# A change to a kernel

A Trainium2 kernel in raw Bass. Each change is traced through the code before it is run; then its result is given, and at the end why.

## The inputs

The reference program's inputs, by name, type and shape:

~~~text
x: float32 [4, 256, 256]
ctx_512: float32 [4, 256, 64]
L0_xattn_W0: float32 [8, 64, 32]
L0_xattn_a_self0: float32 [8, 32]
L0_xattn_a_neigh0: float32 [8, 32]
L0_xattn_b0: float32 [8, 32]
L0_xattn_W1: float32 [8, 256, 32]
L0_xattn_a_self1: float32 [8, 32]
L0_xattn_a_neigh1: float32 [8, 32]
L0_xattn_b1: float32 [8, 32]
L0_ffn_w_router: float32 [256, 8]
L0_ffn_w_gate: float32 [8, 256, 512]
L0_ffn_w_up: float32 [8, 256, 512]
L0_ffn_w_down: float32 [8, 512, 256]
L1_xattn_Wq: float32 [64, 64]
L1_xattn_Wk: float32 [64, 64]
L1_xattn_gamma_raw: float32 []
L1_ffn_ln1_w: float32 [256]
L1_ffn_ln2_w: float32 [256]
L1_ffn_Wq: float32 [256, 4096]
L1_ffn_Wk: float32 [256, 512]
L1_ffn_Wv: float32 [256, 512]
L1_ffn_Wo: float32 [4096, 256]
L1_ffn_Wr: float32 [256, 32]
L1_ffn_expert_bias: float32 [32]
L1_ffn_Wg: float32 [32, 256, 128]
L1_ffn_Wu: float32 [32, 256, 128]
L1_ffn_Wd: float32 [32, 128, 256]
L1_ffn_Wsg: float32 [256, 128]
L1_ffn_Wsu: float32 [256, 128]
L1_ffn_Wsd: float32 [128, 256]
~~~

## The kernel

This version passes the check below. Parts that the changes do not touch are left out, as marked.

~~~python
from contextlib import ExitStack
import numpy as np
import concourse.bass as bass
from concourse import mybir
P = 128
B, N, D = 4, 256, 256
T = B * N // P
NT = N // P
HC = D // P
FC = 64
GH, GO = 8, 32
E0, I0, K0 = 8, 512, 2
# ... lines 13 to 18 left out
NEG = 0.2
ROW = 32
TR = ROW + 2 * GH
QUAD = 4
PAD = 16
RING = 6
O_RING = 6
SLOTS = B * N * K0
# ... lines 27 to 41 left out
def bcast(ap, where, count):
    return ap.unsqueeze(where).to_broadcast(
        list(ap.shape[:where]) + [count] + list(ap.shape[where:]))
# ... lines 45 to 47 left out
    def link(self, ins):
        self.n += 1
        ins.then_inc(self.sem, 1)
        self.eng.wait_ge(self.sem, self.n)
# ... lines 52 to 65 left out
def build(nc, x, ctxT, W0, W1, a_self0, a_neigh0, a_self1, a_neigh1, b01,
          w_router, w_gate, w_up, w_down, WqT, WkT, gamma, ln1, ln2, Wq, Wk, Wv, Wo, Wr, ebias,
          Wg, Wu, Wd, ident_in, ind_in, rope_q, rope_k, causal_in, before_in, out):
    with ExitStack() as ctx:
# ... lines 70 to 73 left out
        bank = [ctx.enter_context(nc.psum_tensor(f"bank{i}", [P, 512], F32)) for i in range(8)]
        xs = sb("xs", [P, T, D])
        actT = sb("actT", [P, HC, B * N])
        norm = sb("norm", [P, T, D])
        kv = sb("kv", [P, 2, B * N])
        ident = sb("ident", [P, P])
# ... lines 80 to 111 left out
        w_tok = sb("w_tok", [P, K0, T])
        sig = kv[:].rearrange("p j n -> p (j n)").rearrange("p (t n) -> p t n", t=T)
        kT = kv[:, 0, :]
        vt = kv[:, 1, :].rearrange("p (t n) -> p t n", t=T)
        flat = lambda a: a[:].rearrange("p a n -> p (a n)")
        adj = flat(norm).rearrange("p (a u n) -> p a u n", a=B, u=NT)
        h1T = flat(actT).rearrange("p (a c n) -> p a c n", a=B, c=HC)
        feat = (rq, rk)
        avec1 = flat(kv)[:, 0:2 * D].rearrange("p (a n) -> p a n", a=2)
        wa_tmp1 = flat(kv)[:, 2 * D:6 * D].rearrange("p (a n) -> p a n", a=4)
        hgT = flat(norm)[:, 0:2 * I0].rearrange("p (a c n) -> p a c n", a=2, c=I0 // P)
        x1T = route[:].rearrange("p a t e -> p (a t e)")[:, 0:2 * HC * N].rearrange("p (a c n) -> p a c n", a=2, c=HC)
        early = ctx.enter_context(ExitStack())
        def sb_early(name, shape, dt=F32):
            return early.enter_context(nc.sbuf_tensor(name, shape, dt))
        first_use = early.enter_context(ExitStack())
        avec = first_use.enter_context(nc.sbuf_tensor("avec", [P, 2, D], F32))
        wa_tmp = first_use.enter_context(nc.sbuf_tensor("wa_tmp", [P, 2, D], F32))
        first_use.close()
        alpha = sb_early("alpha", [P, RING, 2 * N])
        rest = sb_early("rest", [P, 2 * N])
        ctx_all = sb_early("ctx_all", [FC, B * N])
        first_use = early.enter_context(ExitStack())
        qkT = first_use.enter_context(nc.sbuf_tensor("qkT", [FC, 2, B * N], F32))
        ind_f = first_use.enter_context(nc.sbuf_tensor("ind_f", [TR, GH, P + PAD], F32))
        first_use.close()
        alphaT = sb_early("alphaT", [P, 2, QUAD, NT, N])
        w0 = sb_early("w0", [FC, D])
        w1 = sb_early("w1", [P, HC, D])
        bT = sb_early("bT", [P, 2, HC])
        bT1 = sb_early("bT1", [P, 2, HC])
        wst0 = sb_early("wst0", [FC, TR])
        wst1 = sb_early("wst1", [P, HC, TR])
        ind = sb_early("ind", [TR, GH, P + PAD], F32R)
        st_parts = sb_early("st_parts", [TR, 2, N], F32R)
# ... lines 147 to 153 stand in the diff
        w_all = sb_early("w_all", [P, E0, 3, GU])
        early.close()
        wq_g = sb("wq_g", [P, HC, REP * HD])
        wk_g = sb("wk_g", [P, HC, HD])
        nought = sb("nought", [P, 2 * D], BF16)
        sparse = ctx.enter_context(ExitStack())
        def sb_sparse(name, shape, dt=F32):
            return sparse.enter_context(nc.sbuf_tensor(name, shape, dt))
        xg = sb_sparse("xg", [P, 3, D])
        xgT = sb_sparse("xgT", [P, 2, HC, P])
        gact = sb_sparse("gact", [P, 2, I0])
        hid = sb_sparse("hid", [P, 2, I0])
        yg = sb_sparse("yg", [P, 3, D])
        sb_sparse("ahead", [P, 2 * HC * (REP + 1) * HD])
        before = sb_sparse("before", [P, P + TILES])
        ones = sb_sparse("ones", [P, P])
        chosen = sb_sparse("chosen", [P, T, E0])
        spread = sb_sparse("spread", [P, 3, T, E0])
        pick = sb_sparse("pick", [P, T, E0])
        tally = sb_sparse("tally", [P, 4, E0])
        ends = sb_sparse("ends", [P, TILES, E0])
        owner = sb_sparse("owner", [P, TILES])
        w_at = sb_sparse("w_at", [P, TILES], I32)
        last = sb_sparse("last", [P, 2, T])
        sparse.close()
        actT_r = sb("actT_r", [P, 2, HC, B * N], F32R)
        parts = ctx.enter_context(ExitStack())
        def sb_parts(name, shape, dt=F32R):
            return parts.enter_context(nc.sbuf_tensor(name, shape, dt))
        gate_r = sb_parts("gate_r", [P, 2, 2, HC, I1])
        up_r = sb_parts("up_r", [P, 2, 2, HC, I1])
        down_r = sb_parts("down_r", [P, 2, 2, I1 // P, D])
        hidT = sb_parts("hidT", [P, 2, 2, I1 // P, 512])
        gate_0 = sb_parts("gate_0", [P, 2, HC, I1])
        up_0 = sb_parts("up_0", [P, 2, HC, I1])
# ... lines 189 to 193 left out
        swap = sb("swap", [P, 2, 512])
        o_ring = sb("o_ring", [P, O_RING, 2, N], F32R)
        gathered = ctx.enter_context(ExitStack())
        gathered.enter_context(nc.sbuf_tensor("first_wo", [P, 2, REP, D], F32))
        ytok = gathered.enter_context(nc.sbuf_tensor("ytok", [P, K0, T, D], F32))
        gathered.close()
        wo_r = sb("wo_r", [P, 2, 2, REP, D], F32R)
        rot_c = sb("rot_c", [P, 2, 512])
        rot_s = sb("rot_s", [P, 2, 512])
        qT = flat(norm).rearrange("p (a n) -> p a n", a=4)
        prob = sb("prob", [P, 4, 3 * P])
        pmin = sb("pmin", [P, 4, 2])
        psum_ = sb("psum_", [P, 4, 2])
        pinv = sb("pinv", [P, 4, 2])
        probT = sb("probT", [P, 2, 3 * P])
        norm2 = sb("norm2", [P, T // 2, D])
        ms = sb("ms", [P, T])
        rms = sb("rms", [P, T])
        wo_g = sb("wo_g", [P, REP, D])
        gate_w = sb("gate_w", [P, 2, HC, I1])
        up_w = sb("up_w", [P, 2, HC, I1])
        down_w = sb("down_w", [P, 2, I1 // P, D])
        x_rows = nc.dram_tensor("x_rows", (TILES * P, D), F32, kind="Internal").ap()
        y_rows = nc.dram_tensor("y_rows", (TILES * P, D), F32, kind="Internal").ap()
        S = {n: sem(n) for n in (
            "x_in", "ident_in", "const_in", "gat_in", "gat1_in", "sim_in", "w_all_in", "before_in",
            "zero_out", "xg_in0", "xg_in1", "xg_in2", "y_out0", "y_out1", "y_out2",
            *(f"tok_in{t}" for t in range(T)),
            "att_in", "wqk_in", "wv_in", "wo_in", "moe_in0", "moe_in1",
            "dve_held", "pe_held", "pool_held", "sp_held",
            "dve_chain", "pool_chain", "act_chain",
            "zero_done", "wa_done", "sd_done", "row_zeroed",
            "chosen_done", "count_ready", "slot_done", "owner_done", "rows_out",
            "xg_turned", "xgT_copied", "gate_ready", "up_ready", "gact_done", "hid_done",
            "hid_turned", "hgT_copied", "y_ready", "y_copied", "tok_added", "sig_kept", "sig_scaled", "gam_half", "rest_added", "tok_rms", "x3_rms", "tok_lead", "pow_base", "x3_mixed", "resid", "rest_scaled", "rest_blent",
# ... lines 229 to 235 stand in the diff
            "logit_ready", "rexp_done", "rmax_done", "sq_done", "ms_done", "rms_done", "norm2_done", "norm2T_ready", "x3_added",
            "gu1", "silu1", "hid1", "down1", "acc1", "whi1", "wlo1", "hidf1", "hidh1", "actT_hi", "actT_lo",
            "wqk_hi", "wqk_lo", "wo_hi", "wo_lo",
            "q_ready", "q_swapped", "q_taken", "q_sin", "q_rot",
            "s_ready", "s_shift", "p_exp", "p_inv", "p_norm", "pT_ready", "pT_copied",
            "o_ready", "o_high", "o_copied", "o_used", "wo_added", "nought_set",
            "out_done")}
        expert_in = {1: (S["moe_in0"], S["moe_in1"])}
        mix = {
            1: dict(E=E1 + 1, IC=I1 // P, scale=1.0, wt=wt1, gu=S["gu1"], silu=S["silu1"],
                    hid=S["hid1"], down=S["down1"], acc=S["acc1"], whi=S["whi1"], wlo=S["wlo1"],
                    hidf=S["hidf1"], hidh=S["hidh1"], src=(Wg, Wu, Wd)),
        }
        ROUNDS = 2 * B
        UNITS = GH
        QUADS = GH // QUAD
        ALL = ROUNDS * UNITS
        ALLQ = ROUNDS * QUADS
        LAST = ALL + 11
        def starts_in(k, lead):
            r, off = divmod(k + lead, UNITS)
            return r if off == 0 and 1 <= r < ROUNDS else None
        def quad_at(k, lag):
            j, off = divmod(k - lag - 9, QUAD)
            return j if off == 0 and 0 <= j < ALLQ else None
        def round_at(k, lag):
            r, off = divmod(k - lag, UNITS)
            return r if off == 0 and B <= r < ROUNDS else None
        def alphaT_copied(k):
            mine = [u for u in range(k + 1) if copied_by_dve(u) == copied_by_dve(k)]
            return S["alphaT_dve" if copied_by_dve(k) else "alphaT_act"], len(mine)
        def copied_by_dve(k):
            return k % 2 == 1
        Q_BANK, S_BANK, PT_BANK, O_BANK, W_BANK = bank[0:2], bank[2:4], bank[4], bank[5], bank[6:8]
# ... lines 270 to 294 left out
        def job_in(k, lag=0):
            n = next((n for n in range(BLOCKS * JOBS) if n // JOBS * BU + JOB_AT[n % JOBS] == k - lag), None)
            return None if n is None else (n, *divmod(n, JOBS))
# ... lines 298 to 312 left out
        def _(sp):
# ... lines 314 to 372 left out
            sp.wait_ge(S["x1_added"], B)
# ... lines 374 to 415 left out
        def _(pe):
# ... lines 417 to 429 left out
            def graph_attention():
                FEAT, MISC, ZB, PTB, OB = bank[0], bank[1], bank[2:4], bank[4:6], bank[6:8]
                pe.wait_ge(S["wa_done"], 1)
                def sources(r):
                    layer, b = divmod(r, B)
                    if layer == 0:
                        return 1, lambda c: ctx_all[:, b * N:b * N + N]
                    return HC, lambda c: h1T[:, b, c, :]
                def prep(r):
                    if r >= B:
                        pe.wait_ge(S["g_elu"], QUADS * (r - B + 1))
# ... lines 441 to 443 left out
                    for c in range(ks):
                        mm = pe.matmul(MISC[0:TR, 0:N], wst0[:] if r < B else wst1[:, c, :], src(c),
                                       start=c == 0, stop=c == ks - 1)
                    mm.then_inc(S["st_ready"], 1)
                def features(r, nt):
                    if nt == 0 and r >= 1:
                        pe.wait_ge(S["feat_copied"], r)
                    if nt == 0 and r >= B + 3:
                        pe.wait_ge(S["x1_added"], r - B - 2)
                    ks, src = sources(r)
                    for c in range(ks):
                        mm = pe.matmul(FEAT[:, nt * D:nt * D + D], src(c)[:, nt * P:nt * P + P],
                                       w0[:] if r < B else w1[:, c, :], start=c == 0, stop=c == ks - 1)
                    mm.then_inc(S["feat_ready"], 1)
                def edges(k):
                    r, h = divmod(k, UNITS)
                    if h == 0:
                        pe.wait_ge(S["st_copied"], 2 * r + 2)
                    if k >= 2:
                        pe.wait_ge(S["z_copied"], k - 1)
                    pe.matmul(ZB[k % 2].rearrange("p (u n) -> p u n", u=NT), ind[:, h, 0:P],
                              bcast(st_parts[:, r % 2, :], 1, NT), start=True, stop=False)
                    for nt in range(NT):
                        mm = pe.matmul(ZB[k % 2][:, nt * N:nt * N + N].rearrange("p (u n) -> p u n", n=PAD),
                                       st_parts[:, r % 2, nt * P:nt * P + P],
                                       bcast(ind[:, h, P:], 1, N // PAD), start=False, stop=nt == NT - 1)
                    mm.then_inc(S["z_ready"], 1)
                def turn(k):
                    pe.wait_ge(S["alpha_done"], k + 1)
                    if k >= 2:
                        pe.wait_ge(*alphaT_copied(k - 2))
                    for mc in range(NT):
                        for nt in range(NT):
                            mm = pe.transpose(PTB[k % 2][:, mc * N + nt * P:mc * N + nt * P + P],
                                              alpha[:, k % RING, nt * N + mc * P:nt * N + mc * P + P], ident[:])
                    mm.then_inc(S["alphaT_ready"], 1)
                def weigh(j):
                    r, c = divmod(j, QUADS)
                    for h4 in range(QUAD):
                        pe.wait_ge(*alphaT_copied(QUAD * j + h4))
                    if c == 0:
                        pe.wait_ge(S["feat_copied"], r + 1)
                    if j >= 2:
                        pe.wait_ge(S["g_norm"], j - 1)
                    for mc in range(NT):
                        for h4 in range(QUAD):
                            h = QUAD * c + h4
                            pe.matmul(OB[j % 2][h4 * GO:(h4 + 1) * GO, 0:N], feat[r % 2][:, mc, h * GO:(h + 1) * GO],
# ... lines 492 to 499 stand in the diff
                    pe.wait_ge(S["feat_copied"], min(r + 3, ROUNDS))
                    if r > B:
                        pe.wait_ge(S["x1_added"], r - B)
                    for nt in range(NT):
                        for c in range(HC):
                            mm = pe.transpose(FEAT[:, nt * D + c * P:nt * D + c * P + P],
                                              x1T[:, r % 2, c, nt * P:nt * P + P], ident[:])
                    mm.then_inc(S["x1_ready"], 1)
                prep(0)
                for nt in range(NT):
                    features(0, nt)
                for k in range(-1, LAST):
                    if (r := starts_in(k, 4)) is not None:
                        prep(r)
                    if 0 <= k - 4 < ALL:
                        turn(k - 4)
                    if 0 <= k + 1 < ALL:
                        edges(k + 1)
                    for nt in range(NT):
                        if (r := starts_in(k, 3 - nt)) is not None:
                            features(r, nt)
                    if (j := quad_at(k, 0)) is not None:
                        weigh(j)
                    if (r := round_at(k, 17)) is not None:
                        turn_x1(r)
            def turn_norm(which, w=None):
                for t in range(T + 2):
                    if t < T:
                        pe.wait_ge(S["norm_done"], which * T + t + 1)
                        if which * T + t >= 2:
                            pe.wait_ge(S["normT_copied"], which * T + t - 1)
                        for c in range(HC):
                            mm = pe.transpose(bank[t % 2][:, c * P:c * P + P], norm[:, t, c * P:c * P + P], ident[:])
                        mm.then_inc(S["normT_ready"], 1)
                    if w is not None and t >= 2:
# ... lines 535 to 539 left out
                if w is not None:
# ... lines 541 to 582 left out
            def turn2(t):
# ... lines 584 to 588 left out
                for c in range(HC):
                    mm = pe.transpose(turn2_bank(t)[:, c * P:c * P + P], norm2[:, t % 4, c * P:c * P + P], ident[:])
# ... lines 591 to 625 left out
            def sparse_mixture():
# ... lines 627 to 629 left out
                def turn_rows(j):
# ... lines 631 to 633 left out
                    for c in range(HC):
                        mm = pe.transpose(XB[:, j % 2 * D + c * P:j % 2 * D + c * P + P], xg[:, j % 3, c * P:c * P + P], ident[:])
# ... lines 636 to 652 left out
                def turn_hidden(j):
# ... lines 654 to 656 left out
                    for c in range(I0 // P):
                        mm = pe.transpose(HB[:, c * P:c * P + P], hid[:, j % 2, c * P:c * P + P], ident[:])
# ... lines 659 to 682 left out
            def symmetric():
                pe.wait_ge(S["sig_kept"], T)
                for t in range(T):
# ... lines 686 to 688 left out
                    for mt in range(NT):
                        mm = pe.transpose(bank[2 + t % 2][:, mt * P:mt * P + P],
                                          sig[:, b * NT + mt, nt * P:nt * P + P], ident[:])
                    mm.then_inc(S["aT_ready"], 1)
            def turn_rows_norm(t):
# ... lines 694 to 696 left out
                for c in range(HC):
                    mm = pe.transpose(turn_bank(t)[:, c * P:c * P + P], norm_rows(t)[:, c * P:c * P + P], ident[:])
                mm.then_inc(S["normT_ready"], 1)
            def attention():
# ... lines 701 to 741 left out
                def turn(u):
# ... lines 743 to 745 left out
                    for j in range(3):
                        mm = pe.transpose(PT_BANK[:, j * P:j * P + P], prob[:, u % 4, j * P:j * P + P], ident[:])
# ... lines 748 to 775 left out
                for k in range(FIRST, END):
# ... lines 777 to 780 left out
                    if (q := job_in(k)) is not None:
                        project(*q)
                    if k in (AU - 7, AU - 6):
                        turn2(2 * (k - AU + 7))
                        turn2(2 * (k - AU + 7) + 1)
                    if k == AU - 4:
                        logits(0)
                    if k in (AU - 1, AU + 1, AU + 3):
                        s = (k - AU + 1) // 2
                        gate_up(s, s)
                    if 0 <= k - 3 < AU:
                        weigh(k - 3)
                    if 0 <= k - 5 < AU:
                        project_out(k - 5)
                    for t in ROWS_AT.get(k, ()):
                        turn_rows_norm(t)
            pe.wait_ge(S["ident_in"], 16)
            graph_attention()
            pe.wait_ge(S["const_in"], 16 * 5)
            turn_norm(0, wr0)
            rank_slots()
            similarity()
            sparse_mixture()
            symmetric()
            for t in range(2):
                turn_rows_norm(t)
            attention()
            mixture()
        @block.scalar
        def _(act):
            chain = Chain(act, S["act_chain"])
            def roots(src, scale):
                act.activation(sd[:], src, ACT.Sqrt, bias=eps[:, 0:1], scale=scale).then_inc(S["sd_done"], 1)
            def graph_attention():
                FEAT, ZB, PTB = bank[0], bank[2:4], bank[4:6]
                def copy_z(k):
# ... lines 817 to 823 stand in the diff
                                   ).then_inc(S["feat_copied"], 1)
                def exps(k):
# ... lines 826 to 832 stand in the diff
                                             accum_out=row_sum[:, j % 2, nt, k % QUAD:k % QUAD + 1])
                    ins.then_inc(S["alpha_done"], 1)
                def copy_T(k):
                    act.wait_ge(S["alphaT_ready"], k + 1)
                    j = k // QUAD
                    if j >= 2:
                        act.wait_ge(S["av_done"], j - 1)
                    act.activation(alphaT[:, j % 2, k % QUAD].rearrange("p m n -> p (m n)"), PTB[k % 2][:],
                                   ACT.Copy).then_inc(S["alphaT_act"], 1)
                def exp_out(j):
                    layer, c = j // QUADS // B, j % QUADS
                    act.wait_ge(S["g_norm"], j + 1)
                    if j >= 1:
                        act.wait_ge(S["g_elu"], j)
                    act.activation(g_exp[:], g_out[:, j % 2, :], ACT.Exp, bias=bT[:, layer, c:c + 1]
                                   ).then_inc(S["g_exps"], 1)
                copy_features(0)
                for k in range(LAST):
                    if k < ALL:
                        copy_z(k)
                    if 0 <= k - 3 < ALL:
                        exps(k - 3)
                    if 0 <= k - 5 < ALL and not copied_by_dve(k - 5):
                        copy_T(k - 5)
                    if (j := quad_at(k, 1)) is not None:
                        exp_out(j)
                    if (r := starts_in(k, 1)) is not None:
                        copy_features(r)
            def high_parts(e, par):
                m = mix[1]
                act.wait_ge(expert_in[1][par], e * 24 + (48 - 24 * par))
                if isinstance(e, int) and e == 0:
                    act.wait_ge(S["q_ready"], BLOCKS * JOBS)
                if not isinstance(e, int) or e >= 3:
                    act.wait_ge(m["down"], e * 4 - 4)
                first = isinstance(e, int) and e in (0, 3)
                for w, r in ((gate_w[:, par], gate_0[:, 0] if first else gate_r[:, par, 0]),
                             (up_w[:, par], up_0[:, 0] if first else up_r[:, par, 0]),
                             (down_w[:, par], down_0[:, 0] if first else down_r[:, par, 0])):
                    act.activation(r, w, ACT.Copy).then_inc(m["whi"], 1)
            def gates(s, mod):
# ... lines 874 to 877 left out
                act.activation(silu[:, mod % 2, :], bank[mod % 2][:], ACT.Silu, scale=m["scale"]).then_inc(m["silu"], 1)
# ... lines 879 to 887 left out
            def squares(t):
# ... lines 889 to 891 left out
                act.activation(sq[:], xs[:, t, :], ACT.Square, scale=1.0 / 16, accum_out=ms[:, t:t + 1]
                               ).then_inc(S["sq_done"], 1)
            def scaled_rows(t):
# ... lines 895 to 897 left out
                act.activation(norm2[:, t % 4, :], xs[:, t, :], ACT.Copy, scale=rms[:, t:t + 1]).then_inc(S["norm2_done"], 1)
            def copy_rows2(t):
                act.wait_ge(S["norm2T_ready"], t // 2 * 2 + 2)
                for c in range(HC):
                    ins = act.activation(actT[:, c, t * P:t * P + P], turn2_bank(t)[:, c * P:c * P + P],
                                         ACT.Copy, scale=lnw[:, 1, c:c + 1])
                ins.then_inc(S["normT_copied"], 1)
            def exps_of_logits(half):
                act.wait_ge(S["logit_ready"], 2 + half)
                act.activation(route[:, 0, 4 * half:4 * half + 4, :], logit_bank(half), ACT.Exp, scale=-1.0
                               ).then_inc(S["rexp_done"], 1)
            def sparse_mixture():
                GB, XB, HB, YB = bank[0:2], bank[4], bank[5], bank[6:8]
                def copy_rows(j):
# ... lines 912 to 914 left out
                    act.activation(xgT[:, j % 2].rearrange("p c n -> p (c n)"), XB[:, j % 2 * D:j % 2 * D + D], ACT.Copy
                                   ).then_inc(S["xgT_copied"], 1)
                def gates(j):
# ... lines 918 to 920 left out
                    act.activation(gact[:, j % 2, :], GB[j % 2][:], ACT.Silu, scale=0.5).then_inc(S["gact_done"], 1)
                def copy_hidden(j):
# ... lines 923 to 925 left out
                    act.activation(hgT[:, j % 2].rearrange("p c n -> p (c n)"), HB[:], ACT.Copy).then_inc(S["hgT_copied"], 1)
                def copy_out(j):
# ... lines 928 to 930 left out
                    act.activation(yg[:, j % 3, :], YB[j % 2][:, 0:D], ACT.Copy).then_inc(S["y_copied"], 1)
# ... lines 932 to 941 left out
            def scaled_copy(which, t, src):
                act.wait_ge(S["normT_ready"], which * T + (t + 1 if t < 4 else t // 2 * 2 + 2))
                for c in range(HC):
                    ins = act.activation(actT[:, c, t * P:t * P + P], src[:, c * P:c * P + P],
                                         ACT.Copy, scale=lnw[:, which - 1, c:c + 1])
# ... lines 947 to 951 left out
            def roots_out(b):
# ... lines 953 to 955 left out
                act.activation(sd3[:, 1, sl], mv3[:, sl, 1], ACT.Sqrt, bias=eps[:, 1:2], scale=1.0 + EPS
                               ).then_inc(S["x3_sd"], 1)
            def high_weights(g, p):
# ... lines 959 to 963 left out
                act.activation(wqk_r[:, g % 2, 0, :, WQK_PARTS[p]], src, ACT.Copy).then_inc(S["wqk_hi"], 1)
            def attention():
                act.wait_ge(S["att_in"], 48)
                def swap_halves(n, blk, i):
# ... lines 968 to 973 left out
                    act.activation(swap[0:64, m % 2, :], Q_BANK[n % 2][64:P, :], ACT.Copy)
                    act.activation(swap[64:P, m % 2, :], Q_BANK[n % 2][0:64, :], ACT.Copy).then_inc(S["q_swapped"], 1)
                def high_outputs(g, p):
# ... lines 977 to 981 left out
                    act.activation(wo_r[:, g % 2, 0, 2 * p:2 * p + 2], wo_g[:, 2 * p:2 * p + 2], ACT.Copy
                                   ).then_inc(S["wo_hi"], 1)
                def exps(u):
                    act.wait_ge(S["s_shift"], u + 1)
                    for nt in range(NT):
                        ins = act.activation(prob[:, u % 4, nt * P:nt * P + (nt + 1) * P],
                                             prob[:, u % 4, nt * P:nt * P + (nt + 1) * P], ACT.Exp,
                                             bias=pmin[:, u % 4, nt:nt + 1], scale=-1.0,
                                             accum_out=psum_[:, u % 4, nt:nt + 1])
                    ins.then_inc(S["p_exp"], 1)
                def copy_T(u):
# ... lines 993 to 995 left out
                    act.activation(probT[:, u % 2, :], PT_BANK[:, 0:3 * P], ACT.Copy).then_inc(S["pT_copied"], 1)
                def high_out(u):
# ... lines 998 to 1000 left out
                    act.activation(o_ring[:, u % O_RING, 0, :], O_BANK[:, 0:N], ACT.Copy).then_inc(S["o_high"], 1)
                for k in range(FIRST, END):
                    if 0 <= k - 4 < AU:
                        high_out(k - 4)
                    if (q := job_in(k, 1)) is not None:
# ... lines 1006 to 1010 left out
                    if (part := wqk_part_in(k)) is not None:
                        high_weights(*part)
                    if (part := wo_part_in(k)) is not None:
# ... lines 1014 to 1029 left out
            def similarity():
                act.wait_ge(S["sim_in"], 48)
                act.activation(gam[:, 1:2], gam[:, 0:1], ACT.Sigmoid).then_inc(S["gam_done"], 1)
                for j in range(2):
                    for half in range(2):
                        act.wait_ge(S["qk_ready"], 2 * j + half + 1)
                        act.activation(qkT[:, j, 512 * half:512 * half + 512], bank[4 + 2 * j + half][0:FC, :], ACT.Copy
                                       ).then_inc(S["qk_copied"], 1)
                for t in range(T):
                    act.wait_ge(S["sim_ready"], t + 1)
                    act.activation(sim[:, t, :], bank[4 + t % 4][:, 0:N], ACT.Copy).then_inc(S["sim_copied"], 1)
                    act.wait_ge(S["sim_copied"], t + 1)
                    act.activation(sig[:, t, :], sim[:, t, :], ACT.Sigmoid, scale=1.0 / 16).then_inc(S["sig_done"], 1)
            act.dma_start(xs[:], x.rearrange("b (u p) c -> p (b u) c", p=P)).then_inc(S["x_in"], 16)
            act.dma_start(ident[:], ident_in).then_inc(S["ident_in"], 16)
            act.wait_ge(S["zero_done"], 1)
            act.wait_ge(S["rstd_done"], 1)
            roots(mv[:, :, 1], 1.0)
            graph_attention()
            act.wait_ge(S["rstd_done"], 2)
            roots(mv[:, :, 1], 1.0)
            act.wait_ge(S["rmax_done"], 1)
            act.activation(route[:, 0, :, 0:E0], route[:, 0, :, 0:E0], ACT.Exp).then_inc(S["rexp_done"], 1)
            for p in range(len(WQK_PARTS)):
                high_weights(0, p)
            similarity()
            sparse_mixture()
            for p in range(len(WQK_PARTS)):
                high_weights(1, p)
            roots_in(0)
            roots_out(0)
            roots_in(1)
            for t in range(NT):
                scaled_copy(1, t, turn_bank(t))
            roots_out(1)
            for t in range(NT, 2 * NT):
                scaled_copy(1, t, turn_bank(t))
            attention()
            mixture()
        @block.gpsimd
# ... lines 1070 to 1090 stand in the diff
            def low_parts(e, par=None):
                m = mix[1]
                first = isinstance(e, int) and e in (0, 3)
                par = e % 2 if isinstance(e, int) else par
                for j, (w, r) in enumerate(((gate_w[:, par], gate_0[:] if first else gate_r[:, par]),
                                            (up_w[:, par], up_0[:] if first else up_r[:, par]),
                                            (down_w[:, par], down_0[:] if first else down_r[:, par]))):
                    pool.wait_ge(m["whi"], e * 3 + (j + 1))
                    pool.tensor_tensor(r[:, 1], w, r[:, 0].bitcast(F32), ALU.subtract).then_inc(m["wlo"], 1)
            def later_low_parts():
                m = mix[1]
                low_parts(3)
                pairs = (m["E"] - 4) // 2
                with pool.Fori(0, pairs) as i:
                    for par in range(2):
                        low_parts(i * 2 + (4 + par), par)
                for e in range(4 + 2 * pairs, m["E"]):
                    low_parts(e)
            pool.wait_ge(S["zero_out"], 16 * TILES)
            pool.wait_ge(S["slot_done"], 1)
            for k in range(K0):
                for t in range(T):
                    pool.indirect_dma_start(
                        out=x_rows, out_offset=bass.IndirectOffsetOnAxis(ap=slot[:, k, t:t + 1], axis=0),
                        in_=norm[:, t, :], in_offset=None).then_inc(S["rows_out"], 16)
            def low_weights(g, p):
                n = len(WQK_PARTS) * g + p + 1
                src = wk_g[:] if p == 0 else wq_g[:, :, 2 * HD * (p - 1):2 * HD * p]
                pool.wait_ge(S["wqk_hi"], n)
                pool.tensor_tensor(wqk_r[:, g % 2, 1, :, WQK_PARTS[p]], src,
                                   wqk_r[:, g % 2, 0, :, WQK_PARTS[p]].bitcast(F32), ALU.subtract).then_inc(S["wqk_lo"], 1)
            def inverse_rms(p):
                sl = slice(2 * p, 2 * p + 2)
                pool.wait_ge(S["sq_done"], 2 * p + 2)
                pool.tensor_scalar(ms[:, sl], ms[:, sl], EPS, None, ALU.add).then_inc(S["ms_done"], 1)
# ... lines 1126 to 1131 left out
            def sines(n, blk, i):
# ... lines 1133 to 1139 left out
                pool.tensor_tensor(rot_s[:, m % 2].rearrange("p (b n) -> p b n", b=2),
                                   swap[:, m % 2].rearrange("p (b n) -> p b n", b=2),
                                   bcast(tab[:, 1, :], 1, 2), ALU.mult).then_inc(S["q_sin"], 1)
# ... lines 1143 to 1160 left out
            def inverse_root(dst, base, src, scale, eps_in, sem, n, m):
                pool.tensor_scalar(base, src, scale, eps_in, ALU.mult, ALU.add).then_inc(S["pow_base"], 1)
# ... lines 1163 to 1206 left out
            for k in range(FIRST, END):
                if (q := job_in(k, 1)) is not None:
# ... lines 1209 to 1211 left out
                if (part := wqk_part_in(k)) is not None:
                    low_weights(*part)
                if (part := wo_part_in(k)) is not None:
# ... lines 1215 to 1232 left out
        def _(dve):
# ... lines 1234 to 1241 left out
            def inverses(n):
                dve.wait_ge(S["sd_done"], n + 1)
                chain.link(dve.reciprocal(rstd[:], sd[:]))
# ... lines 1245 to 1256 left out
            def prepare_second():
# ... lines 1258 to 1263 left out
                chain.link(dve.tensor_scalar(bT1[:], bT[:], -1.0, None, ALU.add))
            def graph_attention():
                FEAT, MISC, PTB, OB = bank[0], bank[1], bank[4:6], bank[6:8]
                chain.link(dve.tensor_scalar(neg_rstd[:], rstd[:], -1.0, None, ALU.mult))
                def neighbours(b):
                    for nt in range(NT):
                        t = NT * b + nt
                        ins = dve.tensor_scalar(adj[:, b, nt, :], xs[:, t, :], mv[:, t, 0:1], neg_rstd[:, t:t + 1],
                                                ALU.subtract, ALU.mult)
                    ins.then_inc(S["adj_ready"], 1)
                def prep(r):
                    dve.wait_ge(S["st_ready"], r + 1)
                    dve.tensor_copy(st_parts[:, r % 2, :], MISC[0:TR, 0:N]).then_inc(S["st_copied"], 1)
                    dve.wait_ge(S["st_copied"], 2 * r + 1)
                    dve.tensor_tensor(st_parts[ROW:, r % 2, :], MISC[ROW:TR, 0:N], st_parts[ROW:, r % 2, :].bitcast(F32),
                                      ALU.subtract).then_inc(S["st_copied"], 1)
                def leak(k):
                    dve.wait_ge(S["z_copied"], k + 1)
                    dve.scalar_tensor_tensor(alpha[:, k % RING, :], alpha[:, k % RING, :], NEG, alpha[:, k % RING, :],
                                             ALU.mult, ALU.min).then_inc(S["z_dve"], 1)
                def edges(k):
                    r, h = divmod(k, UNITS)
                    dve.wait_ge(S["z_pool" if k % 2 else "z_dve"], k // 2 + 1)
                    if h == 0 and r < B:
                        dve.wait_ge(S["adj_bias"], r + 1)
                    for nt in range(NT):
                        ins = dve.tensor_tensor_reduce(
                            out=alpha[:, k % RING, nt * N:nt * N + N], in0=alpha[:, k % RING, nt * N:nt * N + N],
                            in1=adj[:, r % B, nt, :], scale=1.0, scalar=3.0e38, op0=ALU.add, op1=ALU.min,
                            accum_out=edge_min[:, k % RING, nt:nt + 1])
                    ins.then_inc(S["edge_done"], 1)
                def copy_T(k):
                    dve.wait_ge(S["alphaT_ready"], k + 1)
                    j = k // QUAD
                    if j >= 2:
                        dve.wait_ge(S["av_done"], j - 1)
                    dve.tensor_copy(alphaT[:, j % 2, k % QUAD].rearrange("p m n -> p (m n)"), PTB[k % 2][:]
# ... lines 1301 to 1319 stand in the diff
                    dve.wait_ge(S["g_max"], j + 1)
                    if r >= B + 2:
                        dve.wait_ge(S["x1_ready"], r - B - 1)
                    dst = h1T[:, r, c, :] if r < B else x1T[:, r % 2, c, :]
                    dve.scalar_tensor_tensor(dst, g_exp[:], 1.0, g_pos[:, j % 2, :],
                                             ALU.min, ALU.add).then_inc(S["g_elu"], 1)
                def add_x1(r):
                    b = r - B
                    rows = xs[:, NT * b:NT * b + NT, :].rearrange("p u c -> p (u c)")
                    dve.wait_ge(S["x1_ready"], b + 1)
                    dve.tensor_tensor(rows, FEAT[:], rows, ALU.add).then_inc(S["x1_added"], 1)
                neighbours(0)
                prep(0)
                prepare_second()
                for k in range(LAST):
                    if 0 <= k - 2 < ALL:
                        edges(k - 2)
                    if 0 <= k - 1 < ALL and (k - 1) % 2 == 0:
                        leak(k - 1)
                    if 0 <= k - 5 < ALL and copied_by_dve(k - 5):
                        copy_T(k - 5)
                    if (r := starts_in(k, 6)) is not None and r < B:
                        neighbours(r)
                    if (r := starts_in(k, 4)) is not None:
                        prep(r)
                    if (j := quad_at(k, -2)) is not None:
                        invert(j)
                    if (j := quad_at(k, 1)) is not None:
                        divide(j)
                    if (j := quad_at(k, 2)) is not None:
                        elu(j)
                    if (r := round_at(k, 18)) is not None:
                        add_x1(r)
                chain.restart()
                dve.wait_ge(S["x1_added"], B)
            def router0():
# ... lines 1356 to 1359 left out
                dve.tensor_tensor(R(0), logits, bcast(rcol[:, 0, :], 2, E0), ALU.subtract).then_inc(S["rmax_done"], 1)
                dve.wait_ge(S["rexp_done"], 1)
                chain.link(dve.tensor_reduce(rcol[:, 1, :], R(0), X, ALU.add))
                chain.link(dve.reciprocal(rcol[:, 2, :], rcol[:, 1, :]))
                chain.link(dve.memset(padded[:], -1.0))
                chain.link(dve.tensor_tensor(padded[:, :, 0:E0], R(0), bcast(rcol[:, 2, :], 2, E0), ALU.mult))
# ... lines 1366 to 1383 left out
                chain.link(dve.scalar_tensor_tensor(
                    place, bcast(start, 1, T), float(P), bank[3][:, 0:T * E0].rearrange("p (t e) -> p t e", t=T),
# ... lines 1386 to 1392 left out
                chain.link(dve.tensor_tensor(ends[:], bcast(before[:, P:P + TILES], 2, E0), bcast(end, 1, TILES), ALU.is_ge))
                chain.link(dve.tensor_reduce(owner[:], ends[:], X, ALU.add))
                dve.tensor_scalar(w_at[:], owner[:], float(E0 - 1), float(WROW), ALU.min, ALU.mult).then_inc(S["owner_done"], 1)
                for k, test in enumerate((ALU.is_equal, ALU.not_equal)):
                    chain.link(dve.tensor_tensor(pick[:], rank, bcast(last[:, 0, :], 2, E0), test))
                    chain.link(dve.tensor_tensor(pick[:], pick[:], weight, ALU.mult))
                    chain.link(dve.tensor_reduce(w_tok[:, k, :], pick[:], X, ALU.add))
            def router1(half, part):
                ts = slice(4 * half, 4 * half + 4)
                R = lambda j: route[:, j, ts, :]
                if part == 0:
                    dve.wait_ge(S["rexp_done"], 2 + half)
                    chain.link(dve.tensor_scalar(R(0), R(0), 1.0, None, ALU.add))
                    chain.link(dve.reciprocal(R(0), R(0)))
                    chain.link(dve.tensor_tensor(R(1), R(0), bcast(eb[:], 1, T // 2), ALU.add))
# ... lines 1408 to 1417 left out
                chain.link(dve.reciprocal(rcol[:, 1, ts], rcol[:, 0, ts]))
                dve.memset(wt1[:, E1, ts], 1.0)
                chain.link(dve.tensor_tensor(wt1[:, 0:E1, ts].rearrange("p e t -> p t e"), R(4),
                                             bcast(rcol[:, 1, ts], 2, E1), ALU.mult))
# ... lines 1422 to 1552 left out
            def mix_learned(b):
                sl, ts = tiles_of(b)
                if b < 2:
                    dve.wait_ge(S["tok_sd"], b + 1)
                    chain.link(dve.reciprocal(rstd[:, sl], sd[:, sl]))
# ... lines 1558 to 1573 left out
            def normalise_rows(b):
                sl, ts = tiles_of(b)
                dve.wait_ge(S["x3_sd"], b + 1)
                chain.link(dve.reciprocal(rstd3[:, :, sl], sd3[:, :, sl]))
# ... lines 1578 to 1597 left out
            def attention():
                dve.wait_ge(S["att_in"], 48)
                def cosines(n, blk, i):
# ... lines 1601 to 1613 left out
                    dve.tensor_tensor(rot_c[:, m % 2].rearrange("p (b n) -> p b n", b=2),
                                      Q_BANK[n % 2].rearrange("p (b n) -> p b n", b=2),
                                      bcast(tab[:, 0, :], 1, 2), ALU.mult).then_inc(S["q_taken"], 1)
# ... lines 1617 to 1632 left out
                def shift(u):
# ... lines 1634 to 1636 left out
                    for nt in range(NT):
                        ins = dve.tensor_tensor_reduce(
                            out=prob[:, u % 4, nt * P:nt * P + (nt + 1) * P],
                            in0=S_BANK[u % 2][:, nt * P:nt * P + (nt + 1) * P],
                            in1=causal[:, P - nt * P:2 * P], scale=1.0, scalar=3.0e38, op0=ALU.add, op1=ALU.min,
                            accum_out=pmin[:, u % 4, nt:nt + 1])
                    ins.then_inc(S["s_shift"], 1)
                def normalise(u):
                    dve.wait_ge(S["p_exp"], u + 1)
                    dve.reciprocal(pinv[:, u % 4, :], psum_[:, u % 4, :]).then_inc(S["p_inv"], 1)
# ... lines 1647 to 1667 left out
                for k in range(FIRST, END):
# ... lines 1669 to 1674 left out
                    if (q := job_in(k, 2)) is not None:
                        rotate(*q)
                    if (q := job_in(k, 1)) is not None:
# ... lines 1678 to 1714 left out
def kernel(**inputs):
# ... lines 1716 to 1728 left out
    before = np.zeros((P, P + TILES), np.float32)
# ... lines 1730 to 1757 left out
    args["out"] = nc.dram_tensor("out_0", (B, N, D), F32, kind="ExternalOutput").ap()
# ... lines 1759 to 1761 left out
~~~

## The check

Each version is built for the chip and then run in the instruction-level simulator with its race detector on. The run must end, and the outputs must be finite and agree with the reference within bounds. A version can fail by a data race, a semaphore race, a deadlock, NaN or inf, wrong values, a read of memory that it has not written, or a refusal by the build. The simulator fills memory that was never written with NaN and refuses most reads of bytes that still belong to an earlier tile. The race detector takes semaphore waits and drains, with what follows from them, as order. Queue order serves between TensorE's matmuls and transposes, except in the row-tile case below; on another engine it does not order a compute instruction's write after an earlier compute instruction's read, whatever the distance. It also counts as data races, when nothing orders them, two engines on one PSUM bank and 32-partition quadrant, reads included; two matmuls from different row tiles of one tiling mode into one bank and quadrant; and two Pool instructions in which different Q7 cores both read or both write the same 16 partitions, the cores being counted from each operand's start partition. A wait on an engine's compute instruction covers its earlier compute instructions. Most reads of SBUF or PSUM bytes last written under another tensor's name are refused, padding included.

## Change 1, to the kernel above

~~~diff
--- before.py
+++ after.py
@@ -147,7 +147,7 @@
         edge_min = sb_early("edge_min", [P, RING, 2])
         neg_rstd = sb_early("neg_rstd", [P, T])
         row_sum = sb_early("row_sum", [P, 2, NT, QUAD])
-        row_inv = sb_early("row_inv", [P, 2, NT, QUAD, GO])
+        slope = sb_early("slope", [P, 1])
         g_out = sb_early("g_out", [P, 2, N])
         g_exp = sb_early("g_exp", [P, N])
         g_pos = sb_early("g_pos", [P, 2, N])
@@ -229,7 +229,7 @@
             "qk_ready", "qk_copied", "sim_ready", "sim_copied", "sig_done", "gam_done",
             "st_ready", "feat_ready", "feat_copied", "st_copied", "adj_ready",
             "adj_bias", "z_ready", "z_copied", "z_rest", "z_pool", "z_dve", "edge_done", "alpha_done", "alphaT_ready",
-            "alphaT_act", "alphaT_dve", "row_inv", "av_done", "g_norm", "g_max", "g_exps", "g_elu",
+            "alphaT_act", "alphaT_dve", "row_inv", "slope_set", "av_done", "g_norm", "g_max", "g_exps", "g_elu",
             "x1_ready", "x1_added",
             "rstd_done", "norm_done", "normT_ready", "normT_copied",
             "aT_ready", "aT_used", "tok_var", "tok_sd", "x3_var", "x3_sd",
@@ -492,8 +492,7 @@
                                       alphaT[:, j % 2, h4, mc, :], start=mc == 0, stop=mc == NT - 1)
                     pe.wait_ge(S["row_inv"], j + 1)
                     for nt in range(NT):
-                        mm = pe.matmul(OB[j % 2][:, N + nt * P:N + nt * P + P],
-                                       row_inv[:, j % 2, nt].rearrange("p h o -> p (h o)"), ident[:], start=True, stop=True)
+                        mm = pe.transpose(OB[j % 2][:, N + nt * P:N + nt * P + P], bcast(row_sum[:, j % 2, nt], 2, GO), ident[:])
                     mm.then_inc(S["av_done"], 1)
                 def turn_x1(r):
                     pe.wait_ge(S["g_elu"], QUADS * (r + 1))
@@ -817,7 +816,7 @@
                     act.wait_ge(S["z_ready"], k + 1)
                     if k >= RING:
                         act.wait_ge(S["alphaT_ready"], k - RING + 1)
-                    act.activation(alpha[:, k % RING, :], ZB[k % 2][:], ACT.Copy, scale=NEG if k % 2 else 1.0).then_inc(S["z_copied"], 1)
+                    act.activation(alpha[:, k % RING, :], ZB[k % 2][:], ACT.Copy).then_inc(S["z_copied"], 1)
                 def copy_features(r):
                     act.wait_ge(S["feat_ready"], NT * (r + 1))
                     act.activation(feat[r % 2].rearrange("p u c -> p (u c)"), FEAT[:], ACT.Copy
@@ -826,7 +825,7 @@
                     act.wait_ge(S["edge_done"], k + 1)
                     j = k // QUAD
                     if j >= 2:
-                        act.wait_ge(S["row_inv"], j - 1)
+                        act.wait_ge(S["av_done"], j - 1)
                     for nt in range(NT):
                         ins = act.activation(alpha[:, k % RING, nt * N:nt * N + N], alpha[:, k % RING, nt * N:nt * N + N],
                                              ACT.Exp, bias=edge_min[:, k % RING, nt:nt + 1], scale=-1.0,
@@ -1070,21 +1069,30 @@
         def _(pool):
             chain = Chain(pool, S["pool_chain"])
             pool.memset(minus_half[:], -0.5)
+            pool.memset(slope[:], NEG).then_inc(S["slope_set"], 1)
             pool.memset(sq[:], 0.0).then_inc(S["row_zeroed"], 1)
             def bias(b):
                 pool.wait_ge(S["adj_ready"], b + 1)
                 both = adj[:, b].rearrange("p u n -> p (u n)")
                 pool.tensor_scalar(both, both, 1.0, MASK, ALU.add, ALU.mult).then_inc(S["adj_bias"], 1)
+            def positive(j):
+                layer, c = j // QUADS // B, j % QUADS
+                pool.wait_ge(S["g_norm"], j + 1)
+                pool.tensor_scalar(g_pos[:, j % 2, :], g_out[:, j % 2, :], bT1[:, layer, c:c + 1], -1.0,
+                                   ALU.add, ALU.max).then_inc(S["g_max"], 1)
             bias(0)
-            for k in range(ALL):
-                if k % 2:
+            pool.wait_ge(S["slope_set"], 1)
+            for k in range(LAST):
+                if (j := quad_at(k, 1)) is not None:
+                    positive(j)
+                if k < ALL and k % 2:
                     pool.wait_ge(S["z_copied"], k + 1)
                     if k >= 2:
                         pool.wait_ge(S["z_pool"], k // 2)
-                    pool.tensor_scalar(rest[:], alpha[:, k % RING, :], 1.0 / NEG - 1.0, 0.0, ALU.mult, ALU.min
+                    pool.tensor_tensor(rest[:], alpha[:, k % RING, :], slope[:].to_broadcast([P, 2 * N]), ALU.mult
                                        ).then_inc(S["z_rest"], 1)
                     pool.wait_ge(S["z_rest"], k // 2 + 1)
-                    pool.tensor_tensor(alpha[:, k % RING, :], alpha[:, k % RING, :], rest[:], ALU.add
+                    pool.tensor_tensor(alpha[:, k % RING, :], alpha[:, k % RING, :], rest[:], ALU.min
                                        ).then_inc(S["z_pool"], 1)
                 if (r := starts_in(k, 4)) is not None and r < B:
                     bias(r)
@@ -1301,19 +1309,12 @@
                                     ).then_inc(S["alphaT_dve"], 1)
                 def invert(j):
                     dve.wait_ge(S["alpha_done"], QUAD * j + QUAD)
-                    if j >= 2:
-                        dve.wait_ge(S["av_done"], j - 1)
-                    chain.link(dve.reciprocal(row_sum[:, j % 2], row_sum[:, j % 2]))
-                    dve.tensor_copy(row_inv[:, j % 2], bcast(row_sum[:, j % 2], 3, GO)).then_inc(S["row_inv"], 1)
+                    dve.reciprocal(row_sum[:, j % 2], row_sum[:, j % 2]).then_inc(S["row_inv"], 1)
                 def divide(j):
-                    layer, c = j // QUADS // B, j % QUADS
                     dve.wait_ge(S["av_done"], j + 1)
                     chain.link(dve.tensor_copy(g_pos[:, j % 2, :], OB[j % 2][:, N:2 * N]))
                     dve.tensor_tensor(g_out[:, j % 2, :], OB[j % 2][:, 0:N], g_pos[:, j % 2, :], ALU.mult
                                       ).then_inc(S["g_norm"], 1)
-                    dve.wait_ge(S["g_norm"], j + 1)
-                    dve.tensor_scalar(g_pos[:, j % 2, :], g_out[:, j % 2, :], bT1[:, layer, c:c + 1], -1.0,
-                                      ALU.add, ALU.max).then_inc(S["g_max"], 1)
                 def elu(j):
                     r, c = divmod(j, QUADS)
                     dve.wait_ge(S["g_exps"], j + 1)
~~~

### Trace

1. The hunks, in order.
 - SBUF: `row_inv` (2·2·4·32·4 = 2048 B) goes and `slope` [P, 1] comes. `g_out`, `g_exp`, `g_pos` and `w_all` move down.
 - Semaphore `slope_set` is added.
 - PE `weigh`: matmuls of `row_inv` become transposes of broadcast `row_sum` into `OB[j % 2]`, columns N to 2N.
 - ACT `copy_z`: scale is 1 for every k.
 - ACT `exps`: the wait on `row_inv` becomes one on `av_done`.
 - Pool: memset of `slope`; new `positive(j)`; loop runs to LAST; `rest` is a product with `slope`, then a min.
 - DVE `invert`: one in-place reciprocal; its `av_done` wait and the copy go. `divide`: the `g_max` part goes.

2. Space and aliases. Early tensors up to `row_sum` add up to: `alpha` 12288, `rest` 2048, `ctx_all` 4096, `alphaT` 16384, `w0` 1024, `w1` 2048, `bT` and `bT1` 32, `wst0` 192, `wst1` 384, `ind` 4608, `st_parts` 2048, `edge_min` 48, `neg_rstd` 32, `row_sum` 64, so 45296 B. With 5120 B for the g buffers, `w_all` starts near 50420 instead of 52464. Do the later tensors, reopened at the same base, reach it while it lives? REP and HD are left out. With HD = 128 (`swap` exchanges halves of 64) and REP = 4, `wq_g`, `wk_g` and `nought` take 6144, `xg` to `yg` 16384, `ahead` 10240. The rest of the sparse group takes about 3.6 KB with about 24 TILES, ending near 36.3 KB. With REP = 8 it would end near 48.6 KB, still below. `actT_r` ends at 22528, just where `ahead` starts, so the later placement hangs on the base and not on `w_all`. The upper end of `w_all` only shrinks. No new overlap is found, on assumed constants.

3. First writers. `slope` is a new name, near offset 45.3 KB, clear of the first-use tensors: `avec` and `wa_tmp` end at 4096, `qkT` and `ind_f` at 31232. `pool.memset(slope[:], NEG).then_inc(S["slope_set"], 1)` writes it and `pool.wait_ge(S["slope_set"], 1)` stands before the loop. Its last reader, at k = 63, signals `z_pool`, which leads through edges, exps, weigh, elu and x1 to `x1_added`, the count the printed SP line awaits. The semaphore list holds 151 names before and 152 after.

4. Pool arithmetic. Before, at odd k, alpha = 0.2a and rest = min(4·0.2a, 0). The sum was 0.2a for positive a and a for negative a. Now alpha = a, rest = 0.2a and the result is min(a, 0.2a): the same. It also equals DVE's `leak` at even k. Is the scale change matched everywhere? `leak` runs only for even k, whose scale was already 1. Yes.

5. Pool hazards. k = 1: waits `z_copied` 2, writes `rest`, waits `z_rest` 1, writes alpha, `z_pool` 1. k = 3: waits `z_pool` 1 before rewriting `rest`. k = 63: `z_pool` 31, then `z_rest` 32. The broadcast operand is an SBUF fp32 AP of shape [P, 512] with step 0, and all operands start at partition 0, so each Q7 core keeps its own 16 partitions. GpSimd touches no PSUM here: `g_out`, `g_pos` and `bT1` are SBUF.

6. `positive(j)`. `quad_at(k, 1)` gives k = 4j + 10: j = 0 at 10, j = 7 at 38, j = 15 at 70. LAST is 75, so all 16 run. Its inputs: `g_out` is signalled by `g_norm`. `bT1` was written by DVE in `prepare_second` with a chain link before any `g_norm`, so that wait covers it. Output `g_pos[j % 2]`: the DVE product that reads the old contents carries `g_norm` itself, so it is finished.

7. Can DVE at j + 2 overwrite `g_pos` or `g_out` too early? `elu(j)` waits `g_max` j + 1, so Pool is finished with both. The DVE read inside `elu(j)` needs more than queue order. `exp_out(j + 1)` waits `g_elu` j + 1, and `elu(j + 1)` on DVE, at k = 4j + 15, waits the `g_exps` it signals. `divide(j + 2)` comes at 4j + 18, behind that. ACT's read of `g_out` in `exp_out(j)` is covered by `g_exps`. The removed `g_norm` self-wait leaves no DVE reader uncovered. Closed.

8. `row_sum` reuse. Writers: ACT accumulators, then the DVE reciprocal; reader: the PE transposes. ACT for quad j now waits `av_done` j − 1, that is, transposes of quad j − 2 done. Those waited on `row_inv` j − 1, so the reciprocal of j − 2 is done too. j = 2: k = 8 waits `av_done` 1, slot 0 free. j = 15: waits 14, slot 1 free. DVE's `alpha_done` 4j + 4 covers all the quad's exps and inherits that order, so its dropped `av_done` wait is carried by ACT. `row_inv` is incremented once per quad and PE waits j + 1. No race.

9. Does the earlier ACT wait close a cycle? `exps(4j)` runs in ACT iteration 4j + 3 and needs `weigh(j - 2)`, in PE iteration 4j + 1. Before it PE needs `turn(4j - 3)`, from `exps(4j - 3)` in ACT iteration 4j, and edges(4j + 2), from `copy_z(4j)` in iteration 4j. `weigh(j - 2)` needs alphaT copies up to 4j − 5, in iteration 4j. It needs `invert(j - 2)` in DVE iteration 4j − 1, resting on `exps(4j - 5)` in ACT iteration 4j − 2. It needs `g_norm` j − 3, older. At j = 2: ACT 11 needs PE 9, which needs ACT 8. At j = 15: ACT 63, PE 61, ACT 60. No cycle.

10. Pool in the loop: could `positive(j)` hold back a z product that `divide(j)` needs? `divide(j)` is DVE iteration 4j + 10, behind edges(4j + 8); the last odd one before it, 4j + 7, is `z_pool` from Pool iteration 4j + 7. `divide` needs `av_done` from PE 4j + 9, needing ACT up to 4j + 8. Through edges(4j + 6), whose odd predecessors are ≤ 4j + 5, that is also behind Pool. Pool's next z product is at 4j + 11. `elu(j)` at 4j + 11 then finds `g_max`. `bias(r)` at k = 8r − 4 waits `adj_ready` from DVE iteration 8r − 6. No cycle.

11. PSUM. The transposes write `OB[j % 2]` after the weigh matmuls of the bank, whose groups are complete, so clearing written bits harms nothing. The next use, j + 2, waits `g_norm` j + 1, which is `divide(j)`; its copy was linked first. Queue order among PE instructions serves here, with full rows.

12. The new transpose operand. `row_sum[:, j % 2, nt]` is [P, 4]; `bcast(..., 2, GO)` gives [P, 4, 32] with inner step 0. Its 128 elements in order h, o put 1/sum of head h on partitions 32h to 32h + 31, which is what the `row_inv` matmul gave. The dtype is fp32 in and out, and a 4-byte transpose is outside the paired-slot rule of the Trainium skill's PSUM page. Partitions come from dim 0, later dims are element steps. Would the build want a flat 2-D operand? The printed `edges` gives matmul 3-D operands, stationary excepted; the Trainium skill does not say that a step of 0 is barred for this operand. A residual risk remains in the shape handling of `transpose`.

13. Weighing. No race, cycle, value change or unwritten read is found. The riskiest new access is ACT's accumulator write to `row_sum` against PE's transposed read, closed by `act.wait_ge(S["av_done"], j - 1)`. The remaining doubt is a refusal of the broadcast transpose operand. The forecast is a pass.

Verdict before the run: it passes the check (chance of passing: 82 in 100).

### Result

The version was refused by the build.

~~~text
AssertionError: matmul: the stationary operand (lhsT) lowers to [[16, 128], [1, 4], [0, 32]], which must be a [K, M] pattern with exactly one free dimension (got 3 dims including the partition dim); slice or rearrange lhsT so its free dims merge (the compiler back end: "RHS AP can only have one free dimension")
  line 415, in build: @block.tensor
  line 797, in _: graph_attention()
  line 521, in graph_attention: weigh(j)
  line 495, in weigh: mm = pe.transpose(OB[j % 2][:, N + nt * P:N + nt * P + P], bcast(row_sum[:, j % 2, nt], 2, GO), ident[:])
~~~

## Trying a fix

Step 12 named this doubt. In the message, `[1, 4]` is the head dimension and `[0, 32]` is `GO`; steps 1 and 0 cannot merge, and `row_sum` is `transpose`'s stationary operand. A repair needs one free dimension per instruction: one head each, without restoring `row_inv`. No other printed stationary operand has two.

~~~diff
--- before.py
+++ after.py
@@ -493,5 +493,8 @@
                     pe.wait_ge(S["row_inv"], j + 1)
                     for nt in range(NT):
-                        mm = pe.transpose(OB[j % 2][:, N + nt * P:N + nt * P + P], bcast(row_sum[:, j % 2, nt], 2, GO), ident[:])
+                        for h4 in range(QUAD):
+                            mm = pe.matmul(OB[j % 2][h4 * GO:(h4 + 1) * GO, N + nt * P:N + nt * P + P],
+                                           row_sum[:, j % 2, nt, h4:h4 + 1].to_broadcast([P, GO]), ident[:],
+                                           start=True, stop=True)
                     mm.then_inc(S["av_done"], 1)
                 def turn_x1(r):
~~~

Each stationary operand should lower to `[[16, 128], [0, 32]]`, and its output is 32 partitions by 128 columns, in the column tile that the weighing matmuls of that head already use. All read 128 rows, so no row tiles meet, and their groups are closed before `start=True` clears bits. Only the last of the eight signals `av_done`. The step of 0 and faults in the Pool code, not yet built, remain risks; a pass is expected. Chance of passing: 83 in 100.

The patched version was refused by the build.

~~~text
AssertionError: tensor_tensor on nc.gpsimd: min with in0 dt.float32, in1 dt.float32 and out dt.float32 has no Pool-engine datapath: with a floating-point out the Pool engine runs only pow, or add, subtract and mult on floating-point inputs (neuron-cc: NCC_IBIR766 "the Pool engine only supports pow/add/subtract/mult for float TensorTensor", or NCC_IXCG966 / NCC_IXCG083 when in0 is a 32- or 64-bit integer); use nc.vector.tensor_tensor
  line 1763, in kernel: build(nc, **args)
  line 1071, in build: @block.gpsimd
  line 1098, in _: pool.tensor_tensor(alpha[:, k % RING, :], alpha[:, k % RING, :], rest[:], ALU.min
~~~

### A second try, on top of the first

The first fault is gone: the build now passes `weigh` and stops in the Pool block, at a second fault that the first one hid. The message refuses `min` in a `tensor_tensor` on `nc.gpsimd` with float32 inputs and output, where add, subtract and mult on floats and pow are allowed. The change set it off by turning the final `ALU.add` into `ALU.min`; step 4 checked only the arithmetic. Moving it to the Vector engine would undo the division of work. With alpha = a, the repair can supply min(a, 0.2a) through an add. Taking `rest` = min(-0.8a, 0) gives 0.2a for positive a and a for negative a. The old Pool `tensor_scalar` already used `mult` and `min`, so `slope` can hold `NEG - 1.0` as its scalar. No other printed Pool `tensor_tensor` uses min or max.

~~~diff
--- before.py
+++ after.py
@@ -1073,5 +1073,5 @@
             chain = Chain(pool, S["pool_chain"])
             pool.memset(minus_half[:], -0.5)
-            pool.memset(slope[:], NEG).then_inc(S["slope_set"], 1)
+            pool.memset(slope[:], NEG - 1.0).then_inc(S["slope_set"], 1)
             pool.memset(sq[:], 0.0).then_inc(S["row_zeroed"], 1)
             def bias(b):
@@ -1093,8 +1093,8 @@
                     if k >= 2:
                         pool.wait_ge(S["z_pool"], k // 2)
-                    pool.tensor_tensor(rest[:], alpha[:, k % RING, :], slope[:].to_broadcast([P, 2 * N]), ALU.mult
+                    pool.tensor_scalar(rest[:], alpha[:, k % RING, :], slope[:, 0:1], 0.0, ALU.mult, ALU.min
                                        ).then_inc(S["z_rest"], 1)
                     pool.wait_ge(S["z_rest"], k // 2 + 1)
-                    pool.tensor_tensor(alpha[:, k % RING, :], alpha[:, k % RING, :], rest[:], ALU.min
+                    pool.tensor_tensor(alpha[:, k % RING, :], alpha[:, k % RING, :], rest[:], ALU.add
                                        ).then_inc(S["z_pool"], 1)
                 if (r := starts_in(k, 4)) is not None and r < B:
~~~

The add is a form that the Pool engine takes, and the product with `min` runs in a `tensor_scalar` as before the change. Its pointer scalar with an immediate has the form of `positive`. Waits, counts and sizes stay as they are, and `slope_set` still precedes the first read. For a = 1 the result is 0.2, for a = -1 it is -1. The remaining risk is the build's view of `max` in `positive` and a hidden order or space fault. Chance of passing: 84 in 100.

The patched version passed the check.

The run confirms that the broadcast of one head's column is accepted as a stationary operand and that the Pool product, min and add now build; the patched version was not run on a chip. Both faults are cured. Given up are the `transpose` form, four matmuls standing for each one, the `tensor_tensor` product with the broadcast `slope`, and the min as last Pool step. `slope` could be the immediate `NEG - 1.0`, which would make `slope_set` needless; no run tested that.

## Why change 1 failed

Two rules decide the case, and the build's messages state both. The stationary operand of a plain matmul must lower to exactly one free dimension, and `transpose` passes its data as that operand. Before the change `row_inv` held the 32 copies in memory, and `.rearrange("p h o -> p (h o)")` merged its dims into one of step 1 and count 128.

For `tensor_tensor` with a floating-point output, the Pool engine runs only pow, or add, subtract and mult on floating-point inputs. Before the change the only min of that loop stood in a `tensor_scalar`, and the `tensor_tensor` after it was an add.

On a chip. The build refuses this version, so no program exists and nothing reaches a chip.

The trace in hindsight. Step 12 asked the right question: "Would the build want a flat 2-D operand?" It then answered with the 3-D operands in `edges`, while noting "stationary excepted", and left the matter as a residual risk. The Trainium skill's page on TensorE gives a transpose as `out = in.T @ identity`, and a matmul as `lhsT.T @ rhs`, so the data is the stationary side, to which that exception applies.

Two printed places pointed the same way. In `edges` the stationary operands, `ind[:, h, 0:P]` and `st_parts[:, r % 2, nt * P:nt * P + P]`, each have one free dim, and of the two inputs only the moving one carries more. The removed line flattened `row_inv` with a rearrange.

Step 4 showed that min(a, 0.2a) gives the right values, and the patched version keeps those values, apart from rounding, since it forms 0.2a as a - 0.8a. Neither it nor step 5 asked whether the Pool engine has a min in a `tensor_tensor`. The change moved the min from a `tensor_scalar` to a `tensor_tensor`, and that move called for the question. The forecast in step 13 counted one doubt about the build where there were two, and named the `row_sum` reuse as the riskiest access.

Step 3 has a small slip that changes nothing: the last reader of `slope`, the product at k = 63, signals `z_rest`, and the min that waits for it signals `z_pool`. The byte sum of 45296 recounts correctly.

To carry over. When a change replaces a materialised stationary operand of a matmul or `transpose` by a broadcast view, write out its step and count pairs and check that the free dims merge into one; 3-D patterns on the moving operand show nothing about the stationary one. When a change moves an operation such as min from one instruction kind to another, check that the engine has it in the new kind for the dtypes used, besides checking the arithmetic.
